# A change to a kernel

A Trainium2 kernel in raw Bass. Each change is traced through the code before it is run; then its result is given, and at the end why.

## The inputs

From the reference program:

~~~python
kernel_name = 'mk_conv_preact_d1_conv_nchw384_946706'
_drawn_inputs = setup_inputs
def setup_inputs(seed: int = 0):
    np.random.seed(seed)
    _w = jnp.asarray
    def _rec_inputs():
        import jax
        import jax.numpy as jnp
        _gk = jax.random.key(seed)
        x = -4.65e-05 + 0.9999 * jax.random.normal(jax.random.fold_in(_gk, 1), (32, 384, 64, 64), jnp.float32)
        return x
    x = _rec_inputs()
    def _L0_conv_setup():
        import jax, jax.numpy as jnp
        from jax import lax
        import numpy as np
        H, W = (64, 64)
        K = 5
        SIGMA = 0.5
        CHAN_PER_POS = 8
        INIT_STRIDE = 16
        BATCH = 32
        def _num_offsets(h, w, s):
            ny = (h - s) // s * 2 + 1
            nx = (w - s) // s * 2 + 1
            return (ny, nx, ny * nx - 1)
        def _displace(x, off_int):
            _, _, _, h, w = x.shape
            def shift_one(xp, dxy):
                dx, dy = (dxy[0], dxy[1])
                ys = jnp.arange(h) - dy
                xs = jnp.arange(w) - dx
                ym = (ys >= 0) & (ys < h)
                xm = (xs >= 0) & (xs < w)
                ysc = jnp.clip(ys, 0, h - 1)
                xsc = jnp.clip(xs, 0, w - 1)
                out = xp[:, :, ysc][:, :, :, xsc]
                return out * (ym[:, None] & xm[None, :]).astype(xp.dtype)
            return jax.vmap(shift_one, in_axes=(1, 0), out_axes=1)(x, off_int)
        key = jax.random.key(seed)
        k1, k2 = jax.random.split(key)
        ny, nx, npos = _num_offsets(H, W, INIT_STRIDE)
        C = npos * CHAN_PER_POS
        x = jax.random.normal(k1, (BATCH, C, H, W), dtype=jnp.float32)
        offs = []
        for ih in range(-(ny // 2), ny // 2 + 1):
            for iw in range(-(nx // 2), nx // 2 + 1):
                if ih == 0 and iw == 0:
                    continue
                offs.append([iw * INIT_STRIDE, ih * INIT_STRIDE])
        offset = jnp.asarray(np.array(offs, dtype=np.float32))
        offset = offset + jax.random.uniform(k2, offset.shape, dtype=jnp.float32, minval=-0.4, maxval=0.4)
        return {'x': x, 'offset': offset}
    _L0_conv_all = _L0_conv_setup()
    _L0_conv_in = {k: v for k, v in _L0_conv_all.items() if k in ('offset', )}
    del _L0_conv_all
    return {
        "x": x,
        "L0_conv_offset": _L0_conv_in["offset"],
    }
def setup_inputs(seed=0):
    import zlib
    import numpy as np
    out = dict(_drawn_inputs(seed))
    spreads = {}
    factors = {}
    for name, (base, spread) in spreads.items():
        noise = np.random.default_rng([zlib.crc32(name.encode()), seed]).standard_normal(out[name].shape)
        drawn = base * np.exp(spread * noise) if base else spread * noise
        out[name] = jnp.asarray(drawn.astype(out[name].dtype))
    for name, factor in factors.items():
        out[name] = (out[name] * factor).astype(out[name].dtype)
    return out
~~~

## The kernel

This version passes the check below.

~~~python
import concourse.bass as bass
from concourse import mybir
from contextlib import ExitStack
F32 = mybir.dt.float32
I32 = mybir.dt.int32
ALU = mybir.AluOpType
ACT = mybir.ActivationFunctionType
AX = mybir.AxisListType
BATCH, CH, HW = 32, 384, 64
P = 128
POSITIONS = 48
B = 2
LANES = 4
R = 4
BLOCKS = HW // R
SUPER = 24
NSUPER = CH // SUPER
Q = SUPER // LANES
POS = 3
QP = Q // POS
GROUPS = 2
QG = Q // GROUPS
ROW = R * HW
STEP = Q * ROW
HALF = QG * ROW
CHUNK = 2 * ROW
CHUNKS = QG
STEPS = BATCH // B
TOTAL = NSUPER * STEPS
SLOTS = 16
PAIR = 2
QUAD = 4
ROUNDS = STEPS // QUAD
AHEAD = QUAD + 1
FIRST = 12
KINDS = R + 1
TAPS = 5
EPS = 1e-5
ROUND = 12582912.0
FAR = 200.0
OUT = 1024.0
def displaced_conv(nc: bass.Bass, x: bass.AP, offset: bass.AP, out: bass.AP):
    def tiled(a):
        return a.rearrange("(m b) (s q a) (h r) w -> m b s (a h) q (r w)", b=B, s=NSUPER, q=Q, a=LANES, r=R)
    x_t, out_t = tiled(x), tiled(out)
    off_row = offset.rearrange("(o p) k -> o (p k)", o=1)
    with ExitStack() as ctx:
        def sb(name, shape, dt=F32):
            return ctx.enter_context(nc.sbuf_tensor(name, shape, dt))
        def sem(name):
            return ctx.enter_context(nc.semaphore(name))
        xin = sb("xin", [P, SLOTS, Q, ROW])
        norm = sb("norm", [P, 2, R, Q * HW])
        y = sb("y", [P, QUAD, POS, R, LANES, 32])
        x2 = sb("x2", [P, QUAD, QP, ROW])
        stats = sb("stats", [P, 2, QUAD, CHUNKS, 3 * GROUPS])
        summands = sb("summands", [P, QUAD, CHUNKS, 3 * GROUPS])
        both = sb("both", [P, 2, QUAD * GROUPS, 3])
        mean_sq = sb("mean_sq", [P, 2, QUAD * GROUPS])
        minus_mean = sb("minus_mean", [P, 2, QUAD * GROUPS])
        inner = sb("inner", [P, 2, QUAD * GROUPS])
        spread = sb("spread", [P, 2, QUAD * GROUPS])
        var = sb("var", [P, 2, QUAD * GROUPS])
        rstd = sb("rstd", [P, 2, QUAD * GROUPS])
        bias = sb("bias", [P, 2, QUAD * GROUPS])
        mhalf = sb("mhalf", [P, QUAD * GROUPS])
        ones = sb("ones", [P, P])
        ay = sb("ay", [P, POS, R, P])
        ax = sb("ax", [P, POS, HW])
        lane_i = sb("lane_i", [P, 1], I32)
        lane = sb("lane", [P, 1])
        half_lane = sb("half_lane", [P, 1])
        low_a = sb("low_a", [P, 1])
        low = sb("low", [P, 1])
        image = sb("image", [P, 1])
        same = sb("same", [P, B])
        back = sb("back", [P, 1])
        column_i = sb("column_i", [P, P // B, B], I32)
        column = sb("column", [P, P // B, B])
        grid_i = sb("grid_i", [P, KINDS, HW], I32)
        grid = sb("grid", [P, KINDS, HW])
        src_i = sb("src_i", [P, R], I32)
        src_col_i = sb("src_col_i", [P, 1], I32)
        src = sb("src", [P, KINDS])
        off = sb("off", [P, POSITIONS, 2])
        offc = sb("offc", [P, POSITIONS, 2])
        rnd_a = sb("rnd_a", [P, POSITIONS, 2])
        rnd = sb("rnd", [P, POSITIONS, 2])
        sub = sb("sub", [P, POSITIONS, 2])
        tap_at = sb("tap_at", [P, TAPS])
        idle = sb("idle", [P, P])
        tap_sq = sb("tap_sq", [P, TAPS, POSITIONS * 2])
        tap_e = sb("tap_e", [P, TAPS, POSITIONS * 2])
        tap_sum = sb("tap_sum", [P, POSITIONS, 2])
        tap_inv = sb("tap_inv", [P, POSITIONS, 2])
        shift5 = sb("shift5", [P, POSITIONS, KINDS])
        sub5 = sb("sub5", [P, POSITIONS, KINDS])
        gain = sb("gain", [P, POSITIONS])
        place5 = sb("place5", [P, POSITIONS, KINDS])
        ok_hi = sb("ok_hi", [P, POSITIONS, KINDS])
        valid5 = sb("valid5", [P, POSITIONS, KINDS])
        place = sb("place", [P, POSITIONS, KINDS])
        t_int = sb("t_int", [P, POS, KINDS, HW])
        t_full = sb("t_full", [P, POS, KINDS, HW])
        t_isq = sb("t_isq", [P, POS, KINDS, HW])
        t_fsq = sb("t_fsq", [P, POS, KINDS, HW])
        t_exp = sb("t_exp", [P, POS, KINDS, HW])
        t_msk = sb("t_msk", [P, POS, KINDS, HW])
        ps = ctx.enter_context(nc.psum_tensor("ps", [P, 2, LANES, 512], F32))
        FIRST_SUMS = slice(POS * P, POS * P + PAIR * GROUPS * 9)
        SUMS = slice(POS * P, POS * P + QUAD * GROUPS * 9)
        loaded = [sem(f"loaded{i}") for i in range(SLOTS)]
        stored = [sem(f"stored{i}") for i in range(SLOTS)]
        off_loaded = sem("off_loaded")
        bn_done = sem("bn_done")
        summands_free = sem("summands_free")
        copied = sem("copied")
        first_summands = sem("first_summands")
        summands_ready = sem("summands_ready")
        stat_summed = sem("stat_summed")
        first_sums = sem("first_sums")
        sums_ready = sem("sums_ready")
        small = sem("small")
        coef_ready = sem("coef_ready")
        norm0_ready = sem("norm0_ready")
        norm1_ready = sem("norm1_ready")
        norm1_free = sem("norm1_free")
        rows2_free = sem("rows2_free")
        y_done = sem("y_done")
        y_ready = sem("y_ready")
        last_lane_ready = sem("last_lane_ready")
        x_started = sem("x_started")
        x_done = sem("x_done")
        x2_ready = sem("x2_ready")
        result0_ready = sem("result0_ready")
        result1_ready = sem("result1_ready")
        consts = sem("consts")
        lanes_made = sem("lanes_made")
        idle_made = sem("idle_made")
        filled = sem("filled")
        shifts = sem("shifts")
        prep = sem("prep")
        taps_sq = sem("taps_sq")
        fractions = sem("fractions")
        taps_exp = sem("taps_exp")
        dist_ready = sem("dist_ready")
        sq_ready = sem("sq_ready")
        exp_ready = sem("exp_ready")
        made = sem("made")
        mats_ready = [sem(f"mats{k}_ready") for k in range(POS)]
        half0_ready = sem("half0_ready")
        ax_ready = sem("ax_ready")
        block = ctx.enter_context(nc.Block())
        SMALLS = 6
        ADDS = 2
        SPARE = 2
        IOTAS = 3 * LANES
        FILLS = 2
        def run(one_round):
            def superblock(c, head=False, tail=False):
                for g in range(ROUNDS):
                    one_round(c, g, head and g == 0, tail and g == ROUNDS - 1)
            superblock(0, head=True)
            with nc_engine[0].Fori(1, NSUPER - 1) as c:
                superblock(c)
            superblock(NSUPER - 1, tail=True)
        nc_engine = [None]
        @block.sync
        def _(sync):
            sync.dma_start(off[:, :, :], off_row.to_broadcast([P, 2 * POSITIONS])).then_inc(off_loaded, 16)
            def load(c, s):
                for b in range(B):
                    sync.dma_start(xin[b:P:B, s], x_t[s, b, c]).then_inc(loaded[s], 16)
            for s in range(SLOTS):
                if s == FIRST:
                    sync.wait_ge(y_done, 3)
                load(0, s)
            with sync.Fori(1, NSUPER) as c:
                for s in range(SLOTS):
                    sync.wait_ge(stored[s], 16 * B * c)
                    load(c, s)
            for s in range(SLOTS):
                sync.wait_ge(stored[s], 16 * B * NSUPER)
        @block.gpsimd
        def _(pool):
            nc_engine[0] = pool
            for a in range(LANES):
                rows = slice(32 * a, 32 * a + 32)
                pool.iota(lane_i[rows], pattern=[[0, 1]], base=0, channel_multiplier=1).then_inc(lanes_made, 1)
                pool.iota(src_i[rows, 0:R], pattern=[[1, R]], base=0, channel_multiplier=R // B).then_inc(lanes_made, 1)
                pool.iota(src_col_i[rows], pattern=[[0, 1]], base=32 * (a % 2), channel_multiplier=1).then_inc(lanes_made, 1)
            for a in range(LANES):
                rows = slice(32 * a, 32 * a + 32)
                pool.iota(grid_i[rows, 0:R, :], pattern=[[1, R], [-1, R], [-R, BLOCKS]], base=int(OUT),
                          channel_multiplier=R // B).then_inc(consts, 1)
                pool.iota(grid_i[rows, R:KINDS, :], pattern=[[0, 1], [-1, HW]], base=int(OUT) + 32 * (a % 2),
                          channel_multiplier=1).then_inc(consts, 1)
            pool.wait_ge(lanes_made, IOTAS)
            pool.wait_ge(consts, 2 * LANES)
            pool.iota(column_i[:], pattern=[[0, P // B], [1, B]], base=0, channel_multiplier=0).then_inc(consts, 1)
            pool.wait_ge(consts, 2 * LANES + 1)
            pool.tensor_copy(column[:], column_i[:]).then_inc(consts, 1)
            pool.tensor_copy(grid[:], grid_i[:]).then_inc(consts, 1)
            pool.wait_ge(filled, 1)
            pool.wait_ge(consts, 2 * LANES + 3)
            pool.tensor_scalar(ones[:].rearrange("p (n b) -> p n b", b=B), column[:], image[:, 0:1],
                               1.0 / (CHUNKS * P // B), ALU.is_equal, ALU.mult).then_inc(filled, 1)
            pool.tensor_scalar(grid[:, 0:R], grid[:, 0:R], back[:, 0:1], 0.0, ALU.add, ALU.add).then_inc(consts, 1)
            pool.wait_ge(consts, 2 * LANES + 4)
            pool.wait_ge(filled, FILLS)
            def whole_distances(c):
                pool.wait_ge(shifts, 1)
                pool.tensor_tensor(t_int[:], grid[:, None, :, :].to_broadcast([P, POS, KINDS, HW]),
                                   place[:, bass.ds(POS * c, POS), :].unsqueeze(3).to_broadcast([P, POS, KINDS, HW]),
                                   ALU.add).then_inc(dist_ready, 1)
            def full_distances(c):
                pool.wait_ge(fractions, 2)
                pool.wait_ge(dist_ready, 2 * c + 1)
                pool.tensor_tensor(t_full[:], t_int[:],
                                   sub5[:, bass.ds(POS * c, POS), :].unsqueeze(3).to_broadcast([P, POS, KINDS, HW]),
                                   ALU.add).then_inc(dist_ready, 1)
            def fill_rows(c):
                pool.wait_ge(made, c + 1)
                if c is not 0:
                    pool.wait_ge(y_done, STEPS * c)
                pool.sem_inc(rows2_free, 1)
                for part in range(B):
                    filled_k = pool.tensor_scalar(ay[:, POS - 1].rearrange("p r (m b) -> p (r m) b", b=B)[:, :, part],
                                                  t_msk[:, POS - 1, 0:R].rearrange("p r m -> p (r m)"),
                                                  same[:, part:part + 1], 0.0, ALU.mult, ALU.add)
                filled_k.then_inc(mats_ready[POS - 1], STEPS)
            def column_matrices(c):
                pool.wait_ge(made, c + 1)
                if c is not 0:
                    pool.wait_ge(x_done, ADDS * STEPS * c)
                pool.tensor_tensor(ax[:], t_msk[:, :, R, :],
                                   gain[:, bass.ds(POS * c, POS)].unsqueeze(2).to_broadcast([P, POS, HW]),
                                   ALU.mult).then_inc(ax_ready, STEPS)
            def make_summands(quad, v, early=None, first=False):
                part = slice(0, QUAD) if early is None else slice(PAIR * early, PAIR * (early + 1))
                if early is None:
                    pool.wait_ge(bn_done, QUAD * CHUNKS * (quad + 1))
                    if first:
                        pool.wait_ge(stat_summed, 2)
                    else:
                        pool.wait_ge(y_done, QUAD * (quad - 1) + 1)
                    number = quad + 2
                else:
                    pool.wait_ge(bn_done, PAIR * CHUNKS * (early + 1))
                    number = early + 1
                pool.sem_inc(summands_free, 1)
                source = stats[:, v, part].rearrange("p t n (g f) -> p (t n g) f", f=3)
                target = summands[:, part].rearrange("p t n (g f) -> p (t n g) f", f=3)
                pool.tensor_scalar(target[:, :, 1:3], source[:, :, 1:3], 1.0, 0.0, ALU.mult, ALU.add).then_inc(copied, 1)
                pool.wait_ge(copied, number)
                ready = pool.tensor_tensor(target[:, :, 0:1], source[:, :, 1:2], source[:, :, 1:2], ALU.mult)
                if early is None:
                    ready.then_inc(summands_ready, QUAD)
                else:
                    ready.then_inc(first_summands, 1)
            def coefficients(quad, v, early=None, used=True):
                part = slice(0, QUAD * GROUPS)
                if early is None:
                    pool.wait_ge(sums_ready, QUAD * quad)
                    if used:
                        pool.wait_ge(norm0_ready, QUAD * (quad - 1))
                        pool.wait_ge(norm1_ready, QUAD * (quad - 1))
                    number = quad + 1
                else:
                    part = slice(PAIR * GROUPS * early, PAIR * GROUPS * (early + 1))
                    pool.wait_ge(first_sums, early + 1)
                    number = early
                mean = both[:, v, part, 1]
                pool.tensor_tensor(mean_sq[:, v, part], mean, mean, ALU.mult).then_inc(small, 1)
                pool.tensor_scalar(minus_mean[:, v, part], mean, -1.0, 0.0, ALU.mult, ALU.add).then_inc(small, 1)
                pool.tensor_scalar(inner[:, v, part], both[:, v, part, 2], 2.0 / CHUNK, EPS, ALU.mult,
                                   ALU.add).then_inc(small, 1)
                pool.wait_ge(small, SMALLS * number + 3)
                pool.tensor_tensor(spread[:, v, part], inner[:, v, part], both[:, v, part, 0], ALU.add).then_inc(small, 1)
                pool.wait_ge(small, SMALLS * number + 4)
                pool.tensor_tensor(var[:, v, part], spread[:, v, part], mean_sq[:, v, part],
                                   ALU.subtract).then_inc(small, 1)
                pool.wait_ge(small, SMALLS * number + 5)
                pool.tensor_tensor(rstd[:, v, part], var[:, v, part], mhalf[:, part], ALU.pow).then_inc(small, 1)
                pool.wait_ge(small, SMALLS * number + 6)
                pool.tensor_tensor(bias[:, v, part], minus_mean[:, v, part], rstd[:, v, part],
                                   ALU.mult).then_inc(coef_ready, 1)
            def add_third(t, s):
                pool.wait_ge(x2_ready, t + 1 + SPARE)
                at = xin[:, s, 4:6, :]
                pool.tensor_tensor(at, x2[:, s % QUAD], at, ALU.add).then_inc(result0_ready, 1)
            def normalise(t, s, quad, first=False):
                pool.wait_ge(coef_ready, (s // PAIR + 1) if first else quad + 2)
                if not (first and s < 2):
                    pool.wait_ge(y_done, t - 1)
                pool.sem_inc(norm1_free, 1)
                cv, col = s // QUAD % 2, GROUPS * (s % QUAD) + 1
                cols = slice(QG * HW, 2 * QG * HW)
                pool.tensor_scalar(norm[:, s % 2, :, cols].rearrange("p r (q w) -> p q r w", w=HW),
                                   xin[:, s, QG:].rearrange("p q (r w) -> p q r w", w=HW),
                                   rstd[:, cv, col:col + 1], bias[:, cv, col:col + 1],
                                   ALU.mult, ALU.add).then_inc(norm1_ready, 1)
            whole_distances(0)
            full_distances(0)
            make_summands(0, 0, early=0)
            coefficients(0, 0, early=0)
            normalise(0, 0, 0, first=True)
            fill_rows(0)
            normalise(1, 1, 0, first=True)
            make_summands(0, 0, early=1)
            column_matrices(0)
            coefficients(0, 0, early=1)
            def one_round(c, g, first, last):
                t, s, quad = STEPS * c + QUAD * g, QUAD * g, ROUNDS * c + g
                if not first:
                    add_third(t - 2, (s - 2) % STEPS)
                normalise(t + 2, s + 2, quad, first)
                if not first:
                    add_third(t - 1, (s - 1) % STEPS)
                if g == 0 and not first:
                    column_matrices(c)
                normalise(t + 3, s + 3, quad, first)
                if last:
                    pool.engine_nop().then_inc(summands_ready, QUAD)
                else:
                    make_summands(quad + 1, (g + 1) % 2, first=first)
                    if first:
                        pool.sem_inc(summands_ready, 2)
                    coefficients(quad + 1, (g + 1) % 2, used=not first)
                    normalise(t + 4, (s + 4) % STEPS, quad + 1)
                    if g == ROUNDS - 1:
                        fill_rows(c + 1)
                    normalise(t + 5, (s + 5) % STEPS, quad + 1)
                add_third(t, s)
                add_third(t + 1, s + 1)
                if last:
                    add_third(t + 2, s + 2)
                    add_third(t + 3, s + 3)
            run(one_round)
        @block.vector
        def _(dve):
            nc_engine[0] = dve
            n = [0]
            def own(ins):
                n[0] += 1
                ins.then_inc(prep, 1)
            def settle():
                dve.wait_ge(prep, n[0])
            def tsc(o, i, s1, s2, op0, op1):
                own(nc.vector.tensor_scalar(o, i, s1, s2, op0, op1))
            def shift_and_fraction():
                for k in range(TAPS):
                    own(dve.memset(tap_at[:, k:k + 1], float(k - TAPS // 2)))
                own(dve.memset(mhalf[:, :], -0.5))
                dve.wait_ge(lanes_made, IOTAS)
                own(nc.vector.tensor_copy(lane[:], lane_i[:]))
                own(nc.vector.tensor_copy(src[:, 0:R], src_i[:]))
                own(nc.vector.tensor_copy(src[:, R:KINDS], src_col_i[:]))
                settle()
                tsc(half_lane[:], lane[:], 0.5, -0.25, ALU.mult, ALU.add)
                settle()
                tsc(low_a[:], half_lane[:], ROUND, 0.0, ALU.add, ALU.add)
                settle()
                tsc(low[:], low_a[:], -ROUND, 0.0, ALU.add, ALU.add)
                settle()
                own(nc.vector.scalar_tensor_tensor(out=image[:], in0=low[:], scalar=-2.0, in1=lane[:],
                                                   op0=ALU.mult, op1=ALU.add))
                settle()
                tsc(back[:], image[:], -float(R // B), 0.0, ALU.mult, ALU.add)
                own(nc.vector.tensor_copy(same[:, 1:2], image[:]))
                tsc(same[:, 0:1], image[:], -1.0, 1.0, ALU.mult, ALU.add)
                settle()
                tsc(src[:, 0:R], src[:, 0:R], back[:, 0:1], 0.0, ALU.add, ALU.add)
                nc.vector.engine_nop().then_inc(filled, 1)
                dve.wait_ge(off_loaded, 16)
                tsc(offc[:], off[:], FAR, -FAR, ALU.min, ALU.max)
                settle()
                tsc(rnd_a[:], offc[:], ROUND, 0.0, ALU.add, ALU.add)
                settle()
                tsc(rnd[:], rnd_a[:], -ROUND, 0.0, ALU.add, ALU.add)
                settle()
                own(nc.vector.tensor_copy(shift5[:, :, 0:R], rnd[:, :, 1:2].to_broadcast([P, POSITIONS, R])))
                own(nc.vector.tensor_copy(shift5[:, :, R:KINDS], rnd[:, :, 0:1]))
                own(nc.vector.tensor_tensor(sub[:], offc[:], rnd[:], ALU.subtract))
                settle()
                nc.vector.engine_nop().then_inc(taps_sq, 1)
                own(nc.vector.tensor_tensor(place5[:], shift5[:],
                                            src[:, None, :].to_broadcast([P, POSITIONS, KINDS]), ALU.add))
                settle()
                tsc(ok_hi[:], place5[:], float(HW - 1), 0.0, ALU.is_le, ALU.add)
                settle()
                own(nc.vector.scalar_tensor_tensor(out=valid5[:], in0=place5[:], scalar=0.0, in1=ok_hi[:],
                                                   op0=ALU.is_ge, op1=ALU.mult))
                settle()
                own(nc.vector.scalar_tensor_tensor(out=place[:], in0=valid5[:], scalar=-OUT, in1=shift5[:],
                                                   op0=ALU.mult, op1=ALU.add))
                settle()
                nc.vector.engine_nop().then_inc(shifts, 1)
            def whole_distances(c):
                nc.vector.tensor_tensor(t_int[:], grid[:, None, :, :].to_broadcast([P, POS, KINDS, HW]),
                                        place[:, bass.ds(POS * c, POS), :].unsqueeze(3).to_broadcast([P, POS, KINDS, HW]),
                                        ALU.add).then_inc(dist_ready, 1)
            def full_distances(c):
                dve.wait_ge(dist_ready, 2 * c + 1)
                nc.vector.tensor_tensor(t_full[:], t_int[:],
                                        sub5[:, bass.ds(POS * c, POS), :].unsqueeze(3).to_broadcast([P, POS, KINDS, HW]),
                                        ALU.add).then_inc(dist_ready, 1)
            def gain_sums():
                dve.wait_ge(taps_exp, 1)
                own(nc.vector.tensor_reduce(tap_sum[:].rearrange("p n k -> p (n k)"),
                                            tap_e[:].rearrange("p t m -> p m t"), AX.X, ALU.add))
            def all_gains():
                settle()
                own(nc.vector.reciprocal(tap_inv[:], tap_sum[:]))
                settle()
                own(nc.vector.tensor_tensor(gain[:], tap_inv[:, :, 0], tap_inv[:, :, 1], ALU.mult))
                settle()
            def values(c):
                dve.wait_ge(exp_ready, c + 1)
                if c is not 0:
                    dve.wait_ge(ax_ready, STEPS * c)
                    for k in range(POS):
                        dve.wait_ge(mats_ready[k], STEPS * c)
                nc.vector.scalar_tensor_tensor(out=t_msk[:].rearrange("p a k w -> p (a k w)"),
                                               in0=t_isq[:].rearrange("p a k w -> p (a k w)"), scalar=4.0,
                                               in1=t_exp[:].rearrange("p a k w -> p (a k w)"),
                                               op0=ALU.is_le, op1=ALU.mult).then_inc(made, 1)
            def fill_image(c):
                dve.wait_ge(made, c + 1)
                nc.vector.tensor_scalar(ay[:, 0].rearrange("p r (m b) -> p (r m) b", b=B)[:, :, 0],
                                        t_msk[:, 0, 0:R].rearrange("p r m -> p (r m)"),
                                        same[:, 0:1], 0.0, ALU.mult, ALU.add).then_inc(half0_ready, STEPS)
            def statistics(c, s, n):
                if n == 0:
                    dve.wait_ge(loaded[s], 16 * B * (c + 1))
                nc.vector.bn_stats(stats[:, s // QUAD % 2, s % QUAD, n, :],
                                   xin[:, s].rearrange("p (g q) f -> p q f g", g=GROUPS)[:, n]).then_inc(bn_done, 1)
            def first_pair_sums(j):
                dve.wait_ge(stat_summed, j + 1)
                nc.vector.tensor_reduce(
                    both[:, 0, PAIR * GROUPS * j:PAIR * GROUPS * (j + 1)].rearrange("p (t g) f -> p t (g f)", t=PAIR),
                    ps[:, j, :, FIRST_SUMS].rearrange("p a (t n e) -> p t e a n", t=PAIR, n=CHUNKS),
                    AX.XY, ALU.add).then_inc(first_sums, 1)
            def sums(quad, v, evicted, read):
                if read:
                    dve.wait_ge(coef_ready, quad)
                dve.wait_ge(y_ready, evicted + 1 + SPARE)
                nc.vector.tensor_reduce(
                    both[:, v].rearrange("p (t g) f -> p t (g f)", t=QUAD),
                    ps[:, 0, :, SUMS].rearrange("p a (t n e) -> p t e a n", t=QUAD, n=CHUNKS),
                    AX.XY, ALU.add).then_inc(sums_ready, QUAD)
            def copy_last_lane(t):
                dve.wait_ge(y_done, t + 1)
                nc.vector.tensor_copy(y[:, QUAD - 1].rearrange("p k r a m -> p a (k r) m")[:, LANES - 1],
                                      ps[:, 1, LANES - 1, 0:POS * P].rearrange("p (n m) -> p n m", m=32)
                                      ).then_inc(last_lane_ready, QUAD)
            def add_x(t, s):
                dve.wait_ge(x_done, ADDS * t + 1)
                at = xin[:, s, 0:4, :].rearrange("p (k h) f -> p h k f", h=QP)
                nc.vector.tensor_tensor(at, ps[:, s % 2, 0:2].rearrange("p h (k f) -> p h k f", k=2), at,
                                        ALU.add).then_inc(result1_ready, 1)
            def all_statistics(c, s):
                for part in range(CHUNKS):
                    statistics(c, s, part)
            shift_and_fraction()
            nc.vector.engine_nop().then_inc(x2_ready, SPARE)
            nc.vector.engine_nop().then_inc(y_ready, SPARE)
            all_statistics(0, 0)
            all_statistics(0, 1)
            gain_sums()
            first_pair_sums(0)
            all_gains()
            values(0)
            fill_image(0)
            all_statistics(0, 2)
            all_statistics(0, 3)
            all_statistics(0, 4)
            first_pair_sums(1)
            nc.vector.engine_nop().then_inc(result1_ready, SPARE)
            def one_round(c, g, first, last):
                t, s, quad = STEPS * c + QUAD * g, QUAD * g, ROUNDS * c + g
                group_follows = c is not NSUPER - 1
                for f in range(s + AHEAD, s + AHEAD + QUAD):
                    if f >= STEPS and not group_follows:
                        continue
                    if f % QUAD == 0:
                        if first:
                            dve.wait_ge(first_summands, 2)
                        else:
                            dve.wait_ge(summands_ready, QUAD * quad + 2)
                    all_statistics(c + f // STEPS, f % STEPS)
                if group_follows:
                    if g == 0:
                        whole_distances(c + 1)
                    if g == 1:
                        full_distances(c + 1)
                    if g == 3:
                        values(c + 1)
                if last:
                    nc.vector.engine_nop().then_inc(sums_ready, QUAD)
                else:
                    sums(quad + 1, (g + 1) % 2, t + 2, read=not first)
                copy_last_lane(t + 3)
                if g == ROUNDS - 1 and group_follows:
                    fill_image(c + 1)
                for j in range(QUAD):
                    add_x(t + j, s + j)
            run(one_round)
        @block.scalar
        def _(act):
            nc_engine[0] = act
            act.wait_ge(consts, 2 * LANES)
            nc.scalar.activation(idle[:], grid_i[:, 0:2, :].rearrange("p k w -> p (k w)"), ACT.Square,
                                 scale=0.7317).then_inc(idle_made, 1)
            act.wait_ge(taps_sq, 1)
            for k in range(TAPS):
                nc.scalar.activation(tap_sq[:, k], sub[:].rearrange("p n k -> p (n k)"), ACT.Square,
                                     bias=tap_at[:, k:k + 1]).then_inc(taps_sq, 1)
            nc.scalar.activation(sub5[:, :, 0:R], sub[:, :, 1:2].to_broadcast([P, POSITIONS, R]),
                                 ACT.Copy).then_inc(fractions, 1)
            nc.scalar.activation(sub5[:, :, R:KINDS], sub[:, :, 0:1], ACT.Copy).then_inc(fractions, 1)
            act.wait_ge(taps_sq, 1 + TAPS)
            nc.scalar.activation(tap_e[:], tap_sq[:], ACT.Exp, scale=-2.0).then_inc(taps_exp, 1)
            def square(c, part):
                source, target = ((t_int, t_isq), (t_full, t_fsq))[part]
                act.wait_ge(dist_ready, 2 * c + part + 1)
                nc.scalar.activation(target[:], source[:], ACT.Square).then_inc(sq_ready, 1)
            def exponential(c):
                act.wait_ge(sq_ready, 2 * c + 2)
                nc.scalar.activation(t_exp[:], t_fsq[:], ACT.Exp, scale=-2.0).then_inc(exp_ready, 1)
            def fill_rows(c, k):
                act.wait_ge(made, c + 1)
                for part in range(1 - k, B):
                    filled_k = nc.scalar.activation(ay[:, k].rearrange("p r (m b) -> p (r m) b", b=B)[:, :, part],
                                                    t_msk[:, k, 0:R].rearrange("p r m -> p (r m)"), ACT.Identity,
                                                    scale=same[:, part:part + 1])
                filled_k.then_inc(mats_ready[k], STEPS)
            def normalise(t, s, quad, first=False):
                act.wait_ge(coef_ready, (s // PAIR + 1) if first else quad + 2)
                if not (first and s < 2):
                    act.wait_ge(y_done, t - 1)
                cv, col = s // QUAD % 2, GROUPS * (s % QUAD)
                cols = slice(0, QG * HW)
                nc.scalar.activation(norm[:, s % 2, :, cols].rearrange("p r (q w) -> p q r w", w=HW),
                                     xin[:, s, 0:QG].rearrange("p q (r w) -> p q r w", w=HW),
                                     ACT.Identity, bias=bias[:, cv, col:col + 1],
                                     scale=rstd[:, cv, col:col + 1]).then_inc(norm0_ready, 1)
            def copy_y(t, j, first):
                lanes = LANES - j // (QUAD - 1)
                act.wait_ge(y_done, t + 1)
                if not first:
                    act.wait_ge(x_done, ADDS * (t - QUAD + 1))
                nc.scalar.activation(y[:, j].rearrange("p k r a m -> p a (k r) m")[:, 0:lanes],
                                     ps[:, j % 2, 0:lanes, 0:POS * P].rearrange("p a (n m) -> p a n m", m=32),
                                     ACT.Copy).then_inc(y_ready, 1)
            square(0, 0)
            square(0, 1)
            exponential(0)
            act.wait_ge(filled, FILLS)
            fill_rows(0, 0)
            normalise(0, 0, 0, first=True)
            fill_rows(0, 1)
            normalise(1, 1, 0, first=True)
            def copy_third(t, s, first=False):
                act.wait_ge(x_done, ADDS * (t + 1))
                if not first:
                    act.wait_ge(result0_ready, t - QUAD + 1)
                nc.scalar.activation(x2[:, s % QUAD], ps[:, s % 2, 2:4, 0:ROW], ACT.Copy).then_inc(x2_ready, 1)
            def store(c, s, t):
                act.wait_ge(result0_ready, t + 1)
                act.wait_ge(result1_ready, SPARE + t + 1)
                for b in range(B):
                    act.dma_start(out_t[s, b, c], xin[b:P:B, s]).then_inc(stored[s], 16)
            def one_round(c, g, first, last):
                t, s, quad = STEPS * c + QUAD * g, QUAD * g, ROUNDS * c + g
                group_follows = c is not NSUPER - 1
                def store_of_last_round(j):
                    if not first:
                        store(c if g else c - 1, (s - QUAD + j) % STEPS, t - QUAD + j)
                if group_follows:
                    if g == 1:
                        square(c + 1, 0)
                    if g == 2:
                        square(c + 1, 1)
                    if g == 3:
                        exponential(c + 1)
                store_of_last_round(0)
                copy_y(t, 0, first)
                normalise(t + 2, s + 2, quad, first)
                copy_y(t + 1, 1, first)
                store_of_last_round(1)
                normalise(t + 3, s + 3, quad, first)
                copy_y(t + 2, 2, first)
                store_of_last_round(2)
                copy_y(t + 3, 3, first)
                store_of_last_round(3)
                border = g == ROUNDS - 1 and group_follows
                if border:
                    fill_rows(c + 1, 0)
                copy_third(t, s, first)
                if not last:
                    normalise(t + 4, (s + 4) % STEPS, quad + 1)
                copy_third(t + 1, s + 1, first)
                if border:
                    fill_rows(c + 1, 1)
                copy_third(t + 2, s + 2, first)
                if last:
                    store(c, s, t)
                else:
                    normalise(t + 5, (s + 5) % STEPS, quad + 1)
                copy_third(t + 3, s + 3, first)
                if last:
                    for j in range(1, QUAD):
                        store(c, s + j, t + j)
            run(one_round)
        @block.tensor
        def _(pe):
            def sum_stats(v, early=None):
                place, part = (SUMS, slice(0, QUAD)) if early is None else (FIRST_SUMS,
                                                                           slice(PAIR * early, PAIR * (early + 1)))
                for a in range(LANES):
                    rows = slice(32 * a, 32 * a + 32)
                    last = nc.tensor.matmul(ps[:, v, a, place], ones[rows, :],
                                            summands[rows, part].rearrange("p t n s -> p (t n s)"),
                                            start=True, stop=True)
                if early is None:
                    last.then_inc(y_done, 1)
                else:
                    last.then_inc(stat_summed, 1)
            def y_product(k, v, ends=False):
                for r in range(R):
                    for a in range(LANES):
                        rows = slice(32 * a, 32 * a + 32)
                        last = nc.tensor.matmul(ps[:, v, a, P * k:P * (k + 1)], norm[rows, v, r, P * k:P * (k + 1)],
                                                ay[rows, k, r, :], start=(r == 0), stop=(r == R - 1))
                if ends:
                    last.then_inc(y_done, 1)
            def x_products(j):
                v = j % 2
                for k in range(POS):
                    for r in range(R):
                        for h, m in ((0, 0), (1, 0), (0, 1), (1, 1)):
                            rows, outs = slice(64 * h, 64 * h + 64), slice(64 * m, 64 * m + 64)
                            at = ROW * (k % 2) + HW * r
                            last = nc.tensor.matmul(ps[outs, v, 2 * (k // 2) + h, at:at + HW],
                                                    y[rows, j, k, r].rearrange("p a m -> p (a m)")[:, outs], ax[rows, k],
                                                    start=True, stop=True)
                    if k > 0:
                        last.then_inc(x_done, 1)
            def y_even(number, early=None):
                pe.wait_ge(norm0_ready, number)
                pe.wait_ge(half0_ready, number)
                pe.wait_ge(mats_ready[0], number)
                y_product(0, 0)
                if early is not None:
                    pe.wait_ge(first_summands, early + 1)
                    sum_stats(1, early)
                pe.wait_ge(norm1_ready, number)
                pe.wait_ge(mats_ready[1], number)
                y_product(1, 0)
                pe.wait_ge(mats_ready[2], number)
                y_product(2, 0, ends=early is not None)
            def y_odd(number):
                pe.wait_ge(norm0_ready, number)
                y_product(0, 1)
                pe.wait_ge(norm1_ready, number)
                y_product(1, 1)
                y_product(2, 1, ends=True)
            def first_stages(one, number):
                after = pe.snap(number + 1)
                pe.wait_ge(x2_ready, one)
                pe.wait_ge(result1_ready, one)
                pe.wait_ge(y_ready, number)
                y_even(number)
                pe.wait_ge(summands_ready, number)
                sum_stats(0)
                second = pe.snap(one + 1)
                pe.wait_ge(x2_ready, second)
                pe.wait_ge(result1_ready, second)
                pe.wait_ge(y_ready, after)
                y_odd(after)
            def second_stages(one):
                pe.wait_ge(ax_ready, one)
                pe.wait_ge(sums_ready, one)
                pe.wait_ge(y_ready, pe.snap(one + 4))
                pe.sem_inc(x_started, 1)
                x_products(0)
                pe.wait_ge(last_lane_ready, one)
                pe.wait_ge(y_ready, pe.snap(one + 5))
                pe.sem_inc(x_started, 1)
                x_products(1)
                two = pe.snap(one + 2)
                pe.wait_ge(x2_ready, two)
                pe.wait_ge(result1_ready, two)
                pe.sem_inc(x_started, 1)
                x_products(2)
                three = pe.snap(one + 3)
                pe.wait_ge(x2_ready, three)
                pe.wait_ge(result1_ready, three)
                pe.sem_inc(x_started, 1)
                x_products(3)
            def idle_products(passes, v):
                with pe.Fori(0, passes):
                    for r in range(R):
                        for a in range(LANES):
                            rows = slice(32 * a, 32 * a + 32)
                            nc.tensor.matmul(ps[:, v, a, POS * P + 72:512], idle[rows, :], idle[rows, 0:56],
                                             start=True, stop=True)
            pe.wait_ge(idle_made, 1)
            idle_products(4, 1)
            pe.wait_ge(filled, FILLS)
            pe.wait_ge(first_summands, 1)
            sum_stats(0, 0)
            idle_products(3, 1)
            pe.wait_ge(first_sums, 1)
            y_even(1, early=1)
            pe.wait_ge(first_sums, 2)
            y_odd(2)
            begin = pe.alloc_register("begin")
            pe.reg_mov(begin, 1 + PAIR)
            with pe.Fori(1, TOTAL + 1, QUAD) as one:
                end = pe.snap(one + QUAD)
                with pe.Fori(begin, end, PAIR) as number:
                    first_stages(one, number)
                pe.reg_mov(begin, end)
                second_stages(one)
_INS = ["x", "L0_conv_offset"]
def kernel(**inputs):
    import numpy as _np
    import concourse.bacc as _bacc
    from concourse import mybir as _mybir
    from concourse.bass_utils import run_bass_kernel_spmd as _run
    nc = _bacc.Bacc("TRN2", target_bir_lowering=False, num_devices=1)
    arrays, args = {}, []
    for name in _INS:
        a = _np.ascontiguousarray(inputs[name])
        arrays[f"in_{name}_dram"] = a
        args.append(nc.dram_tensor(f"in_{name}_dram", a.shape, _mybir.dt.from_np(a.dtype), kind="ExternalInput").ap())
    args.append(nc.dram_tensor("out_dram", (BATCH, CH, HW, HW), F32, kind="ExternalOutput").ap())
    displaced_conv(nc, *args)
    r = _run(nc, [arrays], core_ids=[0])
    return r.results[0]["out_dram"]
~~~

## The check

Each version is built for the chip and then run in the instruction-level simulator with its race detector on. The run must end, and the outputs must be finite and agree with the reference within bounds. A version can fail by a data race, a semaphore race, a deadlock, NaN or inf, wrong values, a read of memory that it has not written, or a refusal by the build. The simulator fills memory that was never written with NaN and refuses most reads of bytes that still belong to an earlier tile.

## Change 1, to the kernel above

~~~diff
--- before.py
+++ after.py
@@ -31,7 +31,7 @@
 PAIR = 2
 QUAD = 4
 ROUNDS = STEPS // QUAD
-AHEAD = QUAD + 1
+AHEAD = 17
 FIRST = 12
 KINDS = R + 1
 TAPS = 5
@@ -173,7 +173,7 @@
                     sync.dma_start(xin[b:P:B, s], x_t[s, b, c]).then_inc(loaded[s], 16)
             for s in range(SLOTS):
                 if s == FIRST:
-                    sync.wait_ge(y_done, 3)
+                    sync.wait_ge(x_done, ADDS * PAIR)
                 load(0, s)
             with sync.Fori(1, NSUPER) as c:
                 for s in range(SLOTS):
@@ -337,6 +337,9 @@
                     add_third(t + 2, s + 2)
                     add_third(t + 3, s + 3)
             run(one_round)
+            pool.engine_nop().then_inc(norm1_ready, PAIR)
+            pool.wait_ge(mats_ready[POS - 1], TOTAL)
+            pool.engine_nop().then_inc(mats_ready[POS - 1], 1)
         @block.vector
         def _(dve):
             nc_engine[0] = dve
@@ -444,16 +447,16 @@
             def sums(quad, v, evicted, read):
                 if read:
                     dve.wait_ge(coef_ready, quad)
-                dve.wait_ge(y_ready, evicted + 1 + SPARE)
+                dve.wait_ge(y_ready, evicted + 1)
                 nc.vector.tensor_reduce(
                     both[:, v].rearrange("p (t g) f -> p t (g f)", t=QUAD),
                     ps[:, 0, :, SUMS].rearrange("p a (t n e) -> p t e a n", t=QUAD, n=CHUNKS),
                     AX.XY, ALU.add).then_inc(sums_ready, QUAD)
-            def copy_last_lane(t):
+            def copy_last_lane(t, j):
                 dve.wait_ge(y_done, t + 1)
-                nc.vector.tensor_copy(y[:, QUAD - 1].rearrange("p k r a m -> p a (k r) m")[:, LANES - 1],
-                                      ps[:, 1, LANES - 1, 0:POS * P].rearrange("p (n m) -> p n m", m=32)
-                                      ).then_inc(last_lane_ready, QUAD)
+                nc.vector.tensor_copy(y[:, j].rearrange("p k r a m -> p a (k r) m")[:, LANES - 1],
+                                      ps[:, j % 2, LANES - 1, 0:POS * P].rearrange("p (n m) -> p n m", m=32)
+                                      ).then_inc(last_lane_ready, 1 + j // (QUAD - 1))
             def add_x(t, s):
                 dve.wait_ge(x_done, ADDS * t + 1)
                 at = xin[:, s, 0:4, :].rearrange("p (k h) f -> p h k f", h=QP)
@@ -464,7 +467,6 @@
                     statistics(c, s, part)
             shift_and_fraction()
             nc.vector.engine_nop().then_inc(x2_ready, SPARE)
-            nc.vector.engine_nop().then_inc(y_ready, SPARE)
             all_statistics(0, 0)
             all_statistics(0, 1)
             gain_sums()
@@ -476,19 +478,30 @@
             all_statistics(0, 3)
             all_statistics(0, 4)
             first_pair_sums(1)
+            for part in range(AHEAD - CHUNKS * (QUAD + 1)):
+                statistics(0, QUAD + 1, part)
             nc.vector.engine_nop().then_inc(result1_ready, SPARE)
             def one_round(c, g, first, last):
                 t, s, quad = STEPS * c + QUAD * g, QUAD * g, ROUNDS * c + g
                 group_follows = c is not NSUPER - 1
-                for f in range(s + AHEAD, s + AHEAD + QUAD):
+                for m in range(QUAD * CHUNKS):
+                    if m == 3:
+                        copy_last_lane(t, 0)
+                    if m == 7:
+                        copy_last_lane(t + 1, 1)
+                    f, part = divmod(CHUNKS * s + AHEAD + m, CHUNKS)
                     if f >= STEPS and not group_follows:
                         continue
-                    if f % QUAD == 0:
+                    if f % QUAD == 0 and part == 0:
                         if first:
                             dve.wait_ge(first_summands, 2)
                         else:
                             dve.wait_ge(summands_ready, QUAD * quad + 2)
-                    all_statistics(c + f // STEPS, f % STEPS)
+                    statistics(c + f // STEPS, f % STEPS, part)
+                if last:
+                    nc.vector.engine_nop().then_inc(sums_ready, QUAD)
+                else:
+                    sums(quad + 1, (g + 1) % 2, t + 2, read=not first)
                 if group_follows:
                     if g == 0:
                         whole_distances(c + 1)
@@ -496,11 +509,7 @@
                         full_distances(c + 1)
                     if g == 3:
                         values(c + 1)
-                if last:
-                    nc.vector.engine_nop().then_inc(sums_ready, QUAD)
-                else:
-                    sums(quad + 1, (g + 1) % 2, t + 2, read=not first)
-                copy_last_lane(t + 3)
+                copy_last_lane(t + 3, QUAD - 1)
                 if g == ROUNDS - 1 and group_follows:
                     fill_image(c + 1)
                 for j in range(QUAD):
@@ -530,6 +539,8 @@
                 nc.scalar.activation(t_exp[:], t_fsq[:], ACT.Exp, scale=-2.0).then_inc(exp_ready, 1)
             def fill_rows(c, k):
                 act.wait_ge(made, c + 1)
+                if k == 0:
+                    act.wait_ge(half0_ready, STEPS * (c + 1))
                 for part in range(1 - k, B):
                     filled_k = nc.scalar.activation(ay[:, k].rearrange("p r (m b) -> p (r m) b", b=B)[:, :, part],
                                                     t_msk[:, k, 0:R].rearrange("p r m -> p (r m)"), ACT.Identity,
@@ -546,7 +557,7 @@
                                      ACT.Identity, bias=bias[:, cv, col:col + 1],
                                      scale=rstd[:, cv, col:col + 1]).then_inc(norm0_ready, 1)
             def copy_y(t, j, first):
-                lanes = LANES - j // (QUAD - 1)
+                lanes = LANES if j == 2 else LANES - 1
                 act.wait_ge(y_done, t + 1)
                 if not first:
                     act.wait_ge(x_done, ADDS * (t - QUAD + 1))
@@ -586,24 +597,26 @@
                         exponential(c + 1)
                 store_of_last_round(0)
                 copy_y(t, 0, first)
+                act.wait_ge(last_lane_ready, t + 1)
                 normalise(t + 2, s + 2, quad, first)
                 copy_y(t + 1, 1, first)
                 store_of_last_round(1)
+                act.wait_ge(last_lane_ready, t + 2)
                 normalise(t + 3, s + 3, quad, first)
                 copy_y(t + 2, 2, first)
                 store_of_last_round(2)
+                store_of_last_round(3)
                 copy_y(t + 3, 3, first)
-                store_of_last_round(3)
                 border = g == ROUNDS - 1 and group_follows
                 if border:
                     fill_rows(c + 1, 0)
                 copy_third(t, s, first)
+                copy_third(t + 1, s + 1, first)
                 if not last:
                     normalise(t + 4, (s + 4) % STEPS, quad + 1)
-                copy_third(t + 1, s + 1, first)
+                copy_third(t + 2, s + 2, first)
                 if border:
                     fill_rows(c + 1, 1)
-                copy_third(t + 2, s + 2, first)
                 if last:
                     store(c, s, t)
                 else:
@@ -613,6 +626,10 @@
                     for j in range(1, QUAD):
                         store(c, s + j, t + j)
             run(one_round)
+            act.wait_ge(norm0_ready, TOTAL)
+            act.sem_inc(norm0_ready, PAIR)
+            act.wait_ge(mats_ready[1], TOTAL)
+            act.sem_inc(mats_ready[1], 1)
         @block.tensor
         def _(pe):
             def sum_stats(v, early=None):
@@ -649,8 +666,6 @@
                         last.then_inc(x_done, 1)
             def y_even(number, early=None):
                 pe.wait_ge(norm0_ready, number)
-                pe.wait_ge(half0_ready, number)
-                pe.wait_ge(mats_ready[0], number)
                 y_product(0, 0)
                 if early is not None:
                     pe.wait_ge(first_summands, early + 1)
@@ -667,26 +682,22 @@
                 y_product(1, 1)
                 y_product(2, 1, ends=True)
             def first_stages(one, number):
-                after = pe.snap(number + 1)
                 pe.wait_ge(x2_ready, one)
                 pe.wait_ge(result1_ready, one)
-                pe.wait_ge(y_ready, number)
                 y_even(number)
                 pe.wait_ge(summands_ready, number)
                 sum_stats(0)
-                second = pe.snap(one + 1)
+                second, after = pe.snap(one + 1), pe.snap(number + 1)
                 pe.wait_ge(x2_ready, second)
                 pe.wait_ge(result1_ready, second)
-                pe.wait_ge(y_ready, after)
                 y_odd(after)
             def second_stages(one):
-                pe.wait_ge(ax_ready, one)
                 pe.wait_ge(sums_ready, one)
-                pe.wait_ge(y_ready, pe.snap(one + 4))
                 pe.sem_inc(x_started, 1)
                 x_products(0)
-                pe.wait_ge(last_lane_ready, one)
-                pe.wait_ge(y_ready, pe.snap(one + 5))
+                three = pe.snap(one + 3)
+                pe.wait_ge(last_lane_ready, three)
+                pe.wait_ge(y_ready, three)
                 pe.sem_inc(x_started, 1)
                 x_products(1)
                 two = pe.snap(one + 2)
@@ -694,7 +705,6 @@
                 pe.wait_ge(result1_ready, two)
                 pe.sem_inc(x_started, 1)
                 x_products(2)
-                three = pe.snap(one + 3)
                 pe.wait_ge(x2_ready, three)
                 pe.wait_ge(result1_ready, three)
                 pe.sem_inc(x_started, 1)
@@ -716,14 +726,17 @@
             y_even(1, early=1)
             pe.wait_ge(first_sums, 2)
             y_odd(2)
-            begin = pe.alloc_register("begin")
-            pe.reg_mov(begin, 1 + PAIR)
+            y_even(3)
+            pe.wait_ge(summands_ready, 3)
+            sum_stats(0)
+            y_odd(4)
             with pe.Fori(1, TOTAL + 1, QUAD) as one:
-                end = pe.snap(one + QUAD)
-                with pe.Fori(begin, end, PAIR) as number:
-                    first_stages(one, number)
-                pe.reg_mov(begin, end)
                 second_stages(one)
+                following = pe.snap(one + QUAD)
+                end = pe.alloc_register("end")
+                pe.reg_alu(end, pe.snap(one + 2 * QUAD), TOTAL + 1 + PAIR, ALU.min)
+                with pe.Fori(following, end, PAIR) as number:
+                    first_stages(following, number)
 _INS = ["x", "L0_conv_offset"]
 def kernel(**inputs):
     import numpy as _np
~~~

### Trace

1. The diff, in order.
 - `AHEAD = 17`: statistics now run ahead by chunks, with CHUNKS = 3. The gate on load slot 12 becomes `x_done` ≥ 4.
 - Pool and ACT tails: extra increments of `norm1_ready`, `mats_ready[2]`, `norm0_ready` and `mats_ready[1]`.
 - `sums`: waits `evicted + 1`. The SPARE increment of `y_ready` is removed.
 - `copy_last_lane(t, j)`: runs for j = 0, 1, 3, with increments 1, 1, 2.
 - DVE round: statistics by chunk; `sums` moved before the matrix work.
 - ACT: `fill_rows(c, 0)` waits `half0_ready`; `copy_y` takes three lanes except for j = 2; two `last_lane_ready` waits are new; stores, `copy_third` and normalises are reordered.
 - PE: the waits on `half0_ready`, `mats_ready[0]`, `ax_ready`, the `y_ready` waits of the y stages and the `y_ready` wait of `x_products(0)` go. The loop is rotated, with a peeled y_even(3)/y_odd(4) and a dummy pair at the end.

2. Statistics. At s = 0 the chunks before the loop are 15 + 2 = 17, and m = 0..11 covers chunks 17..28, f = 5..9. Chunk 24 (f = 8) falls at m = 7, where the slot-reuse wait sits. The 24 chunks that `make_summands(1)` needs arrive by m = 6. Slot 12 is first needed in round 1, and `x_done` ≥ 4 comes in round 0 after x_products(1). No cycle here.

3. `last_lane_ready` totals 4 a round. ACT waits t+1 after copy_y(t) and t+2 after copy_y(t+1). DVE's copies at m == 3 and m == 7 give exactly those values, and need only `y_done` t+1 and t+2. For t = 0, y_odd(2) gives `y_done` 2 without the new waits, so the start does not block. ACT reads banks 0..2 and DVE bank 3, so the banks are disjoint.

4. Does y_even(7) overwrite ps[:,0] before y(5) is evicted, with `y_ready` ≥ number gone? It waits `norm0_ready` ≥ 7. That is normalise(6), which follows copy_y(4) and `last_lane_ready` ≥ 5 on ACT; the ScalarE queue is strict FIFO by the Trainium skill's PSUM page, and the kernel already lets a later ACT increment cover the earlier one in `fill_rows`. For v = 1, number 8 waits normalise(7), after copy_y(5) and `last_lane_ready` ≥ 6. Numbers 5 and 6 follow x products, and `x2_ready` and `result1_ready` ≥ 5 and 6 cover the readers of ps with SPARE = 2. Eviction before the y stages is therefore ordered.

5. Matrices. ay[:,0] is filled by DVE and ACT; ACT now waits `half0_ready` ≥ 16(c+1), fills, and only then performs the normalise that lifts `norm0_ready`. Old readers of ay[:,0] finished by `y_done` t+4, which copy_y(t+3) waited for. Removed `ax_ready`: `column_matrices(c)` precedes normalise(t+3) on Pool, whose `norm1_ready` y_odd(t+4) waits on. Each Pool core works through its own share in order and the increment needs all eight. ax is closed by that wait.

6. y[:,0] and y[:,1] lane 3 are now written by DVE with only a `y_done` wait. Their older readers are x products of the previous round, issued on PE before the y matmuls that give this `y_done`; matmuls complete in program order per the skill's tensor-engine page. The write-after-read is closed.

7. x_products(1) waits `last_lane_ready` ≥ one+3 and `y_ready` ≥ one+3. Four copies a round give t+4 = one+3. So every copy of the round is complete; x_products(2) and (3) follow it.

8. x_products(0) writes ps[:,0], banks 0..3 (`2 * (k // 2) + h`). These banks hold y(t+2), read by copy_y(t+2) on ACT over all four lanes. The removed line was `pe.wait_ge(y_ready, pe.snap(one + 4))`, that is t+3 copies beyond SPARE. What orders the read before the write now? The only wait left is `pe.wait_ge(sums_ready, one)`. In a middle round, say t = 4, one = 5, `sums` waits `y_ready` ≥ t+3 = 7, so copy_y(6) is done, and then raises `sums_ready` to 8. Ordered through DVE.

9. The last round, t = 252, one = 253, s = 12. All chunks from 53 on have f ≥ 16 and `group_follows` is false, so the m loop performs only copy_last_lane(252, 0) and copy_last_lane(253, 1). Then `if last: nc.vector.engine_nop().then_inc(sums_ready, QUAD)` takes `sums_ready` to 256. It is not preceded by a `y_ready` wait; `sums` is in the else branch. DVE has waited only for `y_done` 254.
 PE meanwhile runs y_even(255), whose sum_stats gives `y_done` 255, and y_odd(256). That waits `norm0_ready` ≥ 256, which is normalise(255), standing on ACT before `copy_y(t + 2, 2, first)`. It also waits `norm1_ready` ≥ 256 from Pool, whose normalise(255) waits `y_done` 254. `x2_ready` and `result1_ready` ≥ 254 concern the previous round.
 Then second_stages(253) meets `sums_ready` ≥ 253, already satisfied, and x_products(0) writes banks 0..3 of v = 0.
 copy_y(254) begins on `y_done` ≥ 255 and reads those same banks. No wait on PE's side depends on its completion.

10. Could another path close step 9? `last_lane_ready` ≥ 256 and `y_ready` ≥ 256 stand after x_products(0). `ax_ready`, had it stayed, would not concern copy_y. `summands_ready` in the last round comes from Pool's engine_nop, which follows normalise(255) and not copy_y(254). In program order PE has only y_odd(256) between `y_done` 255 and the write, and it takes time without making an order. ACT may still be occupied by earlier work when `y_done` 255 arrives. The pair is unordered: an ACT read and a TensorE write of the same PSUM banks.

11. The rotated end: one = 253 gives following = 257, end = min(261, 259) = 259, so one dummy pair. It needs `norm0_ready` and `norm1_ready` 258 (256 + 2), `mats_ready[1]` and `mats_ready[2]` 257 (256 + 1), `summands_ready` 257 (2 + 4·64 = 258), `x2_ready` and `result1_ready` 258 (256 + 2). All are reached. The single increments on `mats_ready` follow a wait for 256, and PE hits no deadlock.

12. Weighing: start, middle rounds, matrices and the end pair hold. The one open place is the last round, where the wait that protected ps[:,0] was folded into `sums`, while the `last` branch skips `sums` and signals with a bare nop. A race detector that checks ordering should report copy_y(254) against x_products(0). Values could still come out right in simulated time, since y_odd(256) separates them, so the forecast is a data race rather than wrong values.

Verdict before the run: it fails with a data race (chance of passing: 17 in 100).

### Result

The version failed with a data race.

~~~text
PsumBankConflict: PSUM bank conflict (core 0): PE WRITE(ps) and the earlier Activation READ(ps) both use PSUM bank 0, partitions 0-31, and nothing orders them: the earlier instruction is Activation instruction #1368 and engine PE is only synchronized with Activation instructions through #1367.
Prior Instruction I-2563 : ACT Activation wait:S[x_done]>=502 out=[dt.float32@y_set+3072:[[6144, 128], [32, 4], [128, 12], [1, 32]]] in=[dt.float32@ps_set:[[4096, 128], [512, 4], [1, 384]], 0, 1, 0] func=ActivationFunctionType.Copy  update:S[y_ready]++1
Current Instruction I-2885 :  PE Matmult out=[dt.float32@ps_set:[[4096, 64], [1, 64]]] in=[dt.float32@ax_set:[[192, 64], [1, 64]], dt.float32@y_set:[[6144, 64], [1, 64]]] start_tensor_calc=True stop_tensor_calc=True tile_size=(64, 64) tile_position=(0, 0) 
~~~

## Trying a fix

Step 9 found it: the Activation read of I-2563, `x_done` >= 502, is copy_y(254), as 2·(254 − 4 + 1) = 502, and I-2885 is x_products(0) at one = 253. The `last` nop needs the `y_ready` wait that `sums` has, for 255 copies.

~~~diff
--- before.py
+++ after.py
@@ -500,4 +500,5 @@
                     statistics(c + f // STEPS, f % STEPS, part)
                 if last:
+                    dve.wait_ge(y_ready, t + 3)
                     nc.vector.engine_nop().then_inc(sums_ready, QUAD)
                 else:
~~~

At t = 252 the nop now waits for 255 copies, so `sums_ready` >= 253 carries copy_y(254) to PE before the write. ACT reaches that copy through `y_done` 255 and `last_lane_ready` 254, both given before the nop, so no cycle arises. Later x products and the dummy pair keep their own waits. What remains is a fault in the tail that the stopped run had not reached. Chance of passing: 91 in 100.

The patched version passed the check.

The run confirms the cure in the simulator, its only test: with no chip run, the patched version ends with no race and right values, so no second fault lay behind the first. The added order is the missing one. In the last round DVE now starts `copy_last_lane(t + 3, QUAD - 1)` only after copy_y(254), an overlap given up. A PE wait for `y_ready` ≥ one + 2 before `x_products(0)` would give the same order; it was not run.

## Why change 1 failed

The deciding rule, from the Trainium skill's PSUM page, is that accesses by two engines to one bank and quadrant need an order. The starting kernel had it in `pe.wait_ge(y_ready, pe.snap(one + 4))`: at one = 253 that is 257, SPARE plus 255 copies. By that page an overlap on a chip raises `PSUM_COLLISION` and the reader mostly gets wrong data.

The trace in hindsight. Steps 8 and 9 decide the case and hold: the same signal carries the copy's order in the middle rounds and loses it in the last. The counts of step 11 hold too: `summands_ready` ends at 2 + 4·64 = 258 and the loop end is min(261, 259) = 259. The patched version passes with every other part of the change in place, so in the simulator the waits removed in steps 4 and 5, the DVE copies of step 6 and the dummy pair of step 11 show no fault; on a chip they are not run.

To carry over. When a consumer's own wait is removed because another semaphore implies it, check every place that raises that semaphore, above all a last-trip branch that raises it with a bare nop and skips the wait on the producer.
